# Rescheduling of the last key block in linear attention: split query normalisation, three-step context normalisation, and moved bias adds and copies across the engines

A Trainium2 kernel in raw Bass, reviewed for correctness before it was run.

## The reference

~~~python
import numpy as np
import jax
import jax.numpy as jnp
def _softmax(x, axis=-1):
    return jax.nn.softmax(x, axis=axis)
def _gelu(x):
    return jax.nn.gelu(x, approximate=True)
def _silu(x):
    return jax.nn.silu(x)
def _sigmoid(x):
    return jax.nn.sigmoid(x)
def _layernorm(x, axis=-1, eps=1e-05):
    m = jnp.mean(x, axis=axis, keepdims=True)
    v = jnp.var(x, axis=axis, keepdims=True)
    return (x - m) / jnp.sqrt(v + eps)
def _scatter_add(tgt, idx, src, axis=0):
    return tgt.at[idx].add(src)
def _segment_sum(src, seg, n):
    return jax.ops.segment_sum(src, seg, n)
kernel_name = 'mk_adaln_d1_jaxref_r4_f38356'
def setup_inputs(seed: int=0):
    np.random.seed(seed)
    _w = jnp.asarray
    def _L0_attn_setup():
        import jax, jax.numpy as jnp
        import numpy as np
        HEADS = 16
        DIM_HEAD = 64
        SCALE = DIM_HEAD ** (-0.5)
        key = jax.random.key(seed)
        k1, k2, k3 = jax.random.split(key, 3)
        B, N, D = (4, 1024, 256)
        inner = HEADS * DIM_HEAD
        x = jax.random.normal(k1, (B, N, D), dtype=jnp.float32)
        w_qkv = jax.random.normal(k2, (D, 3 * inner), dtype=jnp.float32) * D ** (-0.5)
        w_out = jax.random.normal(k3, (inner, D), dtype=jnp.float32) * inner ** (-0.5)
        b_out = jnp.zeros((D,), dtype=jnp.float32)
        return {'x': x, 'w_qkv': w_qkv, 'w_out': w_out, 'b_out': b_out}
    _L0_attn_in = _L0_attn_setup()
    def _L0_ffn_setup():
        import jax, jax.numpy as jnp
        import numpy as np
        B, S, F, E, K = (4, 256, 256, 8, 2)
        H = 4 * F
        key = jax.random.key(seed)
        ks = jax.random.split(key, 7)
        def xavier(k, shape):
            fan_in, fan_out = (shape[-2], shape[-1])
            scale = jnp.sqrt(6.0 / (fan_in + fan_out))
            return jax.random.uniform(k, shape, jnp.float32, -scale, scale)
        return {'x': jax.random.normal(ks[0], (B, S, F), jnp.float32), 'Wg': xavier(ks[1], (F, E)), 'bg': jnp.zeros((E,), jnp.float32), 'W1': xavier(ks[2], (E, F, H)), 'b1': jnp.zeros((E, H), jnp.float32), 'W2': xavier(ks[3], (E, H, F)), 'b2': jnp.zeros((E, F), jnp.float32)}
    _L0_ffn_in = _L0_ffn_setup()
    _L0_c = _w((lambda *s: np.random.randn(*s).astype(np.float32) * 0.05)(1, 256))
    _L0_wmod = _w((lambda *s: np.random.randn(*s).astype(np.float32) * 0.05)(256, 6 * 256) * 256 ** (-0.5))
    _d = {'L0_attn_x': _L0_attn_in['x'], 'L0_attn_w_qkv': _L0_attn_in['w_qkv'], 'L0_attn_w_out': _L0_attn_in['w_out'], 'L0_attn_b_out': _L0_attn_in['b_out'], 'L0_ffn_Wg': _L0_ffn_in['Wg'], 'L0_ffn_bg': _L0_ffn_in['bg'], 'L0_ffn_W1': _L0_ffn_in['W1'], 'L0_ffn_b1': _L0_ffn_in['b1'], 'L0_ffn_W2': _L0_ffn_in['W2'], 'L0_ffn_b2': _L0_ffn_in['b2'], 'L0_c': _L0_c, 'L0_wmod': _L0_wmod}
    _x0 = _d['L0_attn_x']
    _d['L0_attn_x'] = jax.random.normal(jax.random.fold_in(jax.random.key(seed), 1), (1, 4096, 256), dtype=_x0.dtype)
    del _x0
    return _d
def reference(L0_attn_x, L0_attn_w_qkv, L0_attn_w_out, L0_attn_b_out, L0_ffn_Wg, L0_ffn_bg, L0_ffn_W1, L0_ffn_b1, L0_ffn_W2, L0_ffn_b2, L0_c, L0_wmod):
    def _L0_attn_ref(x, w_qkv, w_out, b_out):
        import jax, jax.numpy as jnp
        import numpy as np
        HEADS = 16
        DIM_HEAD = 64
        SCALE = DIM_HEAD ** (-0.5)
        B, N, D = x.shape
        inner = HEADS * DIM_HEAD
        qkv = x @ w_qkv
        q, k, v = jnp.split(qkv, 3, axis=-1)
        def to_heads(t):
            return t.reshape(B, N, HEADS, DIM_HEAD).transpose(0, 2, 1, 3)
        q, k, v = (to_heads(q), to_heads(k), to_heads(v))
        q = jax.nn.softmax(q * SCALE, axis=-1)
        k = jax.nn.softmax(k, axis=-2)
        context = jnp.einsum('bhnd,bhne->bhde', q, k)
        out = jnp.einsum('bhde,bhnd->bhne', context, v)
        out = out.transpose(0, 2, 1, 3).reshape(B, N, inner)
        return out @ w_out + b_out
    def _L0_ffn_ref(x, Wg, bg, W1, b1, W2, b2):
        import jax, jax.numpy as jnp
        import numpy as np
        B, S, F, E, K = (4, 256, 256, 8, 2)
        H = 4 * F
        gate_probs = jax.nn.softmax(x @ Wg + bg, axis=-1)
        k = K
        _, top_idx = jax.lax.top_k(gate_probs, k)
        expert_mask = jax.nn.one_hot(top_idx, gate_probs.shape[-1], dtype=gate_probs.dtype).sum(-2)
        selected = gate_probs * expert_mask
        selected = selected / (selected.sum(-1, keepdims=True) + 1e-08)
        h = jax.nn.gelu(jnp.einsum('bsf,efh->bseh', x, W1) + b1)
        expert_out = jnp.einsum('bseh,ehf->bsef', h, W2) + b2[None, None]
        return jnp.einsum('bsef,bse->bsf', expert_out, selected)
    x = L0_attn_x
    mod = (_silu(L0_c) @ L0_wmod).reshape(L0_c.shape[0], 6, 1, -1)
    sa, ca, ga, sb, cb, gb = (mod[:, 0], mod[:, 1], mod[:, 2], mod[:, 3], mod[:, 4], mod[:, 5])
    ga = (2 * (ga >= 0) - 1) * jnp.maximum(jnp.abs(ga), 0.25)
    gb = (2 * (gb >= 0) - 1) * jnp.maximum(jnp.abs(gb), 0.25)
    h = _layernorm(x, axis=-1) * (1 + ca) + sa
    x = x + ga * _L0_attn_ref(h, L0_attn_w_qkv, L0_attn_w_out, L0_attn_b_out)
    h = _layernorm(x, axis=-1) * (1 + cb) + sb
    x = x + gb * _L0_ffn_ref(h, L0_ffn_Wg, L0_ffn_bg, L0_ffn_W1, L0_ffn_b1, L0_ffn_W2, L0_ffn_b2)
    return x
_drawn_inputs = setup_inputs
def setup_inputs(seed=0):
    import zlib
    import numpy as np
    out = dict(_drawn_inputs(seed))
    spreads = {'L0_attn_b_out': (0.0, 0.32),
     'L0_ffn_bg': (0.0, 0.504),
     'L0_ffn_b1': (0.0, 0.512),
     'L0_ffn_b2': (0.0, 0.417)}
    factors = {}
    for name, (base, spread) in spreads.items():
        noise = np.random.default_rng([zlib.crc32(name.encode()), seed]).standard_normal(out[name].shape)
        drawn = base * np.exp(spread * noise) if base else spread * noise
        out[name] = jnp.asarray(drawn.astype(out[name].dtype))
    for name, factor in factors.items():
        out[name] = (out[name] * factor).astype(out[name].dtype)
    return out
~~~

## The kernel before

This version passed the check below.

Parts that the change does not touch are left out, as marked.

~~~python
from contextlib import ExitStack
import concourse.bass as bass
from concourse import mybir
F32 = mybir.dt.float32
F32R = mybir.dt.float32r
BF16 = mybir.dt.bfloat16
F16 = mybir.dt.float16
I32 = mybir.dt.int32
ALU = mybir.AluOpType
ACT = mybir.ActivationFunctionType
AX = mybir.AxisListType.X
P = 128
N = 4096
D = 256
C = D // P
HD = 1024
J = HD // P
DH = 64
TILES = N // P
HALF = N // 2
WHOLE = 12582912.0
ST = 4
SBN = TILES // ST
STOK = ST * P
E = 8
FH = 1024
M = FH // P
GT = 16
GROUPS = TILES // GT
PAIRS = TILES // 2
CH = 4
CHUNKS = TILES // CH
GCH = GT // CH
HB = 3
KR = 4
BT = 384
BI = BT // P
COLS = N // P
META = E + 2
ROW = D + META
MAXB = 128
UNITS = 5
EPS = 1e-5
SCALE = DH ** -0.5
BIG = 3.0e38
def bc(ap, axis, shape):
    return ap.unsqueeze(axis).to_broadcast(shape)
class Link:
    def __init__(self, eng, sem):
        self.eng, self.sem, self.base, self.n = eng, sem, 0, 0
    def link(self, ins):
        self.n += 1
        ins.then_inc(self.sem, 1)
        self.eng.wait_ge(self.sem, self.base + self.n)
    def link_apart(self, ins, turn):
        self.link(ins)
        self.eng.sem_inc(turn, 1)
# ... lines 58 to 67 left out
def adaln_block(nc, x, w_qkv, w_out, b_out, Wg, bg, W1, b1, W2, b2, cvec, wmod, out):
    ctx = ExitStack()
    with ctx:
        def sb(name, shape, dt, stack=ctx, side=None):
            return stack.enter_context(nc.sbuf_tensor(name, shape, dt, side=side))
        def sem(name):
            return ctx.enter_context(nc.semaphore(name))
        ps = ctx.enter_context(nc.psum_tensor("ps", [P, 8, 512], F32))
# ... lines 76 to 203 left out
        xrows = nc.dram_tensor("xrows", [N + BT, ROW], F32).ap()
# ... lines 205 to 217 left out
        s_bgr = sem("s_bgr")
        s_wvT = sem("s_wvT")
        s_wvTc = sem("s_wvTc")
        s_wmod = [sem(f"s_wmod{i}") for i in range(2)]
        s_mod = sem("s_mod")
# ... lines 223 to 226 left out
        s_wlk = sem("s_wlk")
        s_x = [sem(f"s_xin{i}") for i in range(SBN)]
        s_kev = sem("s_kev")
        s_gate = sem("s_gate")
        s_ln = sem("s_ln")
        s_xn = sem("s_xn")
        s_xt = sem("s_xt")
        s_hhi = sem("s_hhi")
        s_hlo = sem("s_hlo")
        s_hlo0 = sem("s_hlo0")
        s_modg = sem("s_modg")
        s_kt = sem("s_kt")
        s_nm = sem("s_nm")
        s_ke = sem("s_ke")
        s_al = sem("s_al")
        s_kT = sem("s_kT")
        s_ctx = sem("s_ctx")
        s_acc = sem("s_acc")
        s_q = sem("s_q")
        s_qs = sem("s_qs")
        s_qe = sem("s_qe")
        s_qr = sem("s_qr")
        s_qn = sem("s_qn")
        s_ctxn = sem("s_ctxn")
        s_zero = sem("s_zero")
        s_cw = sem("s_cw")
        s_cwc = sem("s_cwc")
        s_fold = sem("s_fold")
        s_foldr = sem("s_foldr")
        s_at = sem("s_at")
        s_x1 = sem("s_x1")
        s_xo = [sem(f"s_xo{i}") for i in range(CHUNKS)]
        s_bo = sem("s_bo")
        s_xr = sem("s_xr")
        s_wts = sem("s_wts")
        s_rT = sem("s_rT")
        s_rTc = sem("s_rTc")
        s_lg = sem("s_lg")
        s_lgs = sem("s_lgs")
# ... lines 266 to 304 left out
        s_turn_pe = sem("s_turn_pe")
        s_turn_act = sem("s_turn_act")
        s_turn_pool = sem("s_turn_pool")
        s_dve = sem("s_dve")
        s_pool = sem("s_pool")
        FOUR = 4
        ONE = 1
        THREE = 3
        DMA3 = 48
        CONSTS = 8
        IOTAS = 5
        KT, TR, CX = 4, 6, 7
        LN_OF = (0, 1, 1, 2, 2, 3, 3, 3)
        KN = SBN * J
        LAST = KN - J
        DONE = J - 2
        AT, IX, RT, LG = 0, 3, 4, 6
        AHEAD = 3
        RK0 = GT * E
        MA, MB, MG, MW = 4, 5, 4, 6
        XTB, Y0, Y2 = 4, 6, 3
        XT0 = (4, 6, 0)
        x_t = x.rearrange("a (t p) d -> p (a t) d", p=P)
        out_t = out[0:N, :].rearrange("(t p) d -> p t d", p=P)
        def xt_bank(s, c):
            return (TR, CX)[c] if s == 1 else 2 + c if s == 0 else c
        def three_terms(pairs):
            ops = [(a, b) for (ah, al), (bh, bl) in pairs for a, b in ((ah, bh), (ah, bl), (al, bh))]
            return [(a, b, i == 0, i == len(ops) - 1) for i, (a, b) in enumerate(ops)]
        def products(n):
            if n >= LAST + 2:
                return (n - 2,)
            if n == LAST + 1:
                return (n - 3, n - 2)
            return (n - 4, n - 3) if n >= 4 and n % 2 == 0 else ()
        def paired(m):
            return m < LAST
        def after(eng, sem_, count):
            if count > 0:
# ... lines 344 to 361 left out
        def _(sp):
# ... lines 363 to 366 left out
            sp.dma_start(b1_rows[:, :], b1.rearrange("e (m p) -> (e m) p", p=P)).then_inc(s_c, 16)
            sp.dma_start(x_all[:, 0:ST, :], x_t[:, 0:ST, :]).then_inc(s_x[0], 16)
            wmod_t = wmod.rearrange("(c p) n -> p c n", p=P)
            sp.dma_start(wmod_sb[:, :, 0:2 * D], wmod_t[:, :, 0:2 * D]).then_inc(s_wmod[0], 16)
# ... lines 371 to 374 left out
            for s in (1, 2):
                sp.dma_start(x_all[:, s * ST:(s + 1) * ST, :], x_t[:, s * ST:(s + 1) * ST, :]).then_inc(s_x[s], 16)
            sp.dma_start(wqk_raw[:, :, HD:2 * HD], wqk_t[:, :, HD:2 * HD]).then_inc(s_wk, 16)
            sp.dma_start(wmod_sb[:, :, 2 * D:6 * D], wmod_t[:, :, 2 * D:6 * D]).then_inc(s_wmod[1], 16)
            sp.dma_start(bo_bc[:, :], b_out.partition_broadcast(P)).then_inc(s_small, 16)
            sp.dma_start(bg_bc[:, :], bg.partition_broadcast(P)).then_inc(s_small, 16)
            sp.dma_start(wg_raw[:, :, :], Wg.rearrange("(c p) e -> p c e", p=P)).then_inc(s_small, 16)
            for s in range(3, SBN):
                sp.dma_start(x_all[:, s * ST:(s + 1) * ST, :], x_t[:, s * ST:(s + 1) * ST, :]).then_inc(s_x[s], 16)
            sp.dma_start(wout_sb[:, :, :], w_out.rearrange("(j p) n -> p j n", p=P)).then_inc(s_fold_in, 16)
            sp.wait_ge(s_ctx, KN - J)
            sp.dma_start(wv_raw[:, :, :], w_qkv[:, 2 * HD:3 * HD].rearrange("(c p) n -> p c n", p=P)).then_inc(s_fold_in, 16)
            sp.wait_ge(s_ctx, KN)
            sp.wait_ge(s_acc, KN)
            sp.wait_ge(s_qn, TILES)
            sp.wait_ge(s_al, KN)
            def load_weights(e):
                sp.dma_start(w1_raw[:, :, :], W1[e, :, :].rearrange("(c p) n -> p c n", p=P)).then_inc(s_w1raw, 16)
                sp.dma_start(w2_raw[:, :, :], W2[e, :, :].rearrange("(m p) n -> p m n", p=P)).then_inc(s_w2raw, 16)
            def store_x1(c):
                sp.wait_ge(s_x1, (c + 1) * CH)
                sp.dma_start(out_t[:, c * CH:(c + 1) * CH, :], x_all[:, c * CH:(c + 1) * CH, :]).then_inc(s_xo[c], 16)
            xrows_t = xrows[0:N, :].rearrange("(t p) d -> p t d", p=P)
            def store_rows(c):
                sp.wait_ge(s_x1, (c + 1) * CH)
                sp.dma_start(xrows_t[:, c * CH:(c + 1) * CH, 0:D], x_all[:, c * CH:(c + 1) * CH, :]).then_inc(s_xr, 16)
            def store_weights(g):
                sp.wait_ge(s_wts, g + 1)
# ... lines 403 to 425 left out
        def _(pool):
# ... lines 427 to 438 left out
                      allow_small_or_imprecise_dtypes=True).then_inc(s_const, 1)
            pool.iota(list_next[:, :], pattern=[[N, E]], base=0, channel_multiplier=0,
                      allow_small_or_imprecise_dtypes=True).then_inc(s_const, 1)
            pool.memset(ctx_acc[:, :, :], 0.0).then_inc(s_const, 1)
            def w_low_k(c):
                pool.wait_ge(s_whqk, 2 * C + c + 1)
                pool.tensor_tensor(wqk_lo[:, c, HD:2 * HD], wqk_raw[:, c, HD:2 * HD], wqk_hi[:, c, HD:2 * HD].bitcast(F32), ALU.subtract).then_inc(s_wlk, 1)
            for c in range(C):
                w_low_k(c)
            def h_lo(s, c):
                pool.wait_ge(s_hhi, s * C + (c + 1))
                pool.tensor_tensor(h_q[:, s % HB, 1, c, :], h_all[:, c, s * STOK:(s + 1) * STOK], h_q[:, s % HB, 0, c, :].bitcast(F32), ALU.subtract).then_inc(s_hlo, 1)
            def q_norm(s, i):
                pool.wait_ge(s_qr, s * ST + (i + 1))
                after(pool, s_ctx, (s - 1) * J)
                pool.tensor_tensor(q_n[:, s % 2, i, :].rearrange("p (h d) -> p h d", d=DH),
                                   q_exp[:, i % 2, :].rearrange("p (h d) -> p h d", d=DH),
                                   bc(q_rec[:, i % 2, :], 2, [P, 2 * J, DH]), ALU.mult).then_inc(s_qn, 1)
            for s in range(-1, SBN - 1):
                q_norm(s + 1, 0)
                if s + 2 < SBN:
                    for c in range(C):
                        h_lo(s + 2, c)
                for i in range(1, ST):
                    q_norm(s + 1, i)
            pool.wait_ge(s_ctx, KN)
            pool.wait_ge(s_acc, KN)
            pool.wait_ge(s_al, KN)
            pool.wait_ge(s_fold, 1)
            pool.iota(token_of[:, :], pattern=[[P, TILES]], base=-HALF, channel_multiplier=1,
                      allow_small_or_imprecise_dtypes=True).then_inc(s_iota, 1)
            pool.iota(iota_lo[:, :], pattern=[[1, P]], base=0, channel_multiplier=0,
                      allow_small_or_imprecise_dtypes=True).then_inc(s_iota, 1)
# ... lines 472 to 488 left out
            for i in range(BI):
                pool.indirect_dma_start(listed[:, i, :], None, xrows[:, :],
                                        bass.IndirectOffsetOnAxis(ap=ids[:, i:i + 1], axis=0)).then_inc(s_row0[i], 16)
            pool.wait_ge(s_counts, 1)
# ... lines 493 to 495 left out
            for i in range(BI):
                pool.indirect_dma_start(listed[:, i, :], None, xrows[:, :],
                                        bass.IndirectOffsetOnAxis(ap=ids[:, BI + i:BI + i + 1], axis=0)).then_inc(s_rows, 16)
            pool.wait_ge(s_idxr, 2)
# ... lines 500 to 510 left out
            def scatter(col, gv, size):
# ... lines 512 to 515 left out
                for i in range(size):
                    pool.wait_ge(s_y, gv * 3 + (i + 1 + THREE))
                    pool.sem_inc(s_turn_pool, 1)
                    pool.indirect_dma_start(out[:, :], bass.IndirectOffsetOnAxis(ap=y_id[:, i:i + 1], axis=0),
                                            y[:, i if size == 3 else BI + i, :], None, compute_op=ALU.add).then_inc(s_added, 16)
                pool.reg_add(u, u, size)
            at = pool.alloc_register("at_pool")
# ... lines 523 to 552 left out
        def _(act):
            act.sem_inc(s_gelu, FOUR)
            def h_hi(s, c):
                act.wait_ge(s_xt, s * C + (c + 1))
                if c == 0 and s >= HB:
                    act.wait_ge(s_kt, (s - HB + 1) * J)
# ... lines 559 to 567 left out
            def norm_x(s, tiles=range(ST)):
# ... lines 569 to 574 left out
                if ST - 1 in tiles:
                    last.then_inc(s_xn, 1)
            def q_e(s, i):
                act.wait_ge(s_qs, s * ST + (i + 1))
                act.activation(q_exp[:, i % 2, :], q_exp[:, i % 2, :], ACT.Exp, scale=SCALE).then_inc(s_qe, 1)
            def k_ev(n):
                act.wait_ge(s_kT, n + 1)
                after(act, s_ctx, n - KR + 1)
                act.activation(k_tok[:, n % KR, :, :].rearrange("p t e -> p (t e)"), ps[:, TR, :], ACT.Copy).then_inc(s_kev, 1)
            def k_e(n):
                s, j = divmod(n, J)
                act.wait_ge(s_nm, n + 1)
                after(act, s_kT, n - 1)
# ... lines 588 to 592 left out
            act.activation(silu_t[:, :], silu_c[:, :], ACT.Exp, scale=-1.0).then_inc(s_silu_e, 1)
            def w_high(half, c):
                col = slice(half * 512, (half + 1) * 512)
                act.activation(wqk_hi[:, c, col], wqk_raw[:, c, col], ACT.Copy).then_inc(s_whqk, 1)
            act.wait_ge(s_wq[0], 16)
            w_high(0, 0)
# ... lines 599 to 602 left out
            w_high(1, 1)
            act.wait_ge(s_modr, 1)
            for c in range(C):
                h_hi(0, c)
            act.wait_ge(s_wk, 16)
            for c in range(C):
                act.activation(wqk_hi[:, c, HD:2 * HD], wqk_raw[:, c, HD:2 * HD], ACT.Copy).then_inc(s_whqk, 1)
            q_e(0, 0)
            norm_x(1)
            q_e(0, 1)
            act.wait_ge(s_mod, 2)
            act.activation(gate_raw[:, :, :].rearrange("p k d -> p (k d)"), ps[:, MG, :], ACT.Copy).then_inc(s_modg, 1)
            for c in range(C):
                h_hi(1, c)
            q_e(0, 2)
            for n in range(KN):
                s, j = divmod(n, J)
                k_e(n)
                if n:
                    k_ev(n - 1)
                if s + 2 < SBN:
                    if j < 2:
                        norm_x(s + 2, range(2 * j, 2 * j + 2))
                    elif j == 3:
                        for c in range(C):
                            h_hi(s + 2, c)
                if j % 2 == 0:
                    if j and s + 1 < SBN:
                        q_e(s + 1, j // 2 - 1)
                    elif not j:
                        q_e(s, ST - 1)
                if s == SBN - 1 and j in (6, 7):
                    half = j - 6
                    act.wait_ge(s_wvT, half + 1)
                    act.activation(wvT[:, 4 * half:4 * half + 4, :].rearrange("p j f -> p (j f)"),
                                   ps[:, 2 * half:2 * half + 2, :].rearrange("p b f -> p (b f)"), ACT.Copy).then_inc(s_wvTc, 1)
            k_ev(KN - 1)
            for b in range(4):
                act.wait_ge(s_cw, b + 1)
                act.activation(cw[:, 2 * b:2 * b + 2, :].rearrange("p j d -> p (j d)"), ps[:, b, :], ACT.Copy).then_inc(s_cwc, 1)
            def w_part(par, n):
                if n < 2:
                    act.activation(w1_hi[par][:, n, :], w1_raw[:, n, :], ACT.Copy).then_inc(s_whi, 1)
                else:
                    m = slice((n - 2) * 4, (n - 2) * 4 + 4)
                    act.activation(w2_hi[par][:, m, :], w2_raw[:, m, :], ACT.Copy).then_inc(s_whi, 1)
            def copy_T(q):
                act.wait_ge(s_rT, q + 1)
                after(act, s_lg, q - 1)
                act.activation(x1T[:, q % 2, :], ps[:, RT + q % 2, :], ACT.Copy).then_inc(s_rTc, 1)
            def soft(g):
                act.wait_ge(s_lgs, g + 1)
                act.activation(probs[:, :, :], logit[:, :, :], ACT.Exp).then_inc(s_pe, 1)
            def lo_hot(c, ks=range(2)):
                g, cc = divmod(c, GCH)
                act.wait_ge(s_lohi, g + 1)
                after(act, s_idx, c - GCH + 1)
# ... lines 660 to 702 left out
            def expert(e, par, three, two, last):
                def rows_block(size, parts):
                    T = size * P
# ... lines 706 to 712 left out
                    for k in range(M // 2):
                        act.wait_ge(s_f1, gv * 4 + (k + 1))
                        for m in (2 * k, 2 * k + 1):
                            src = ps[:, k, (m % 2) * T:(m % 2 + 1) * T] if size == 2 else ps[:, m % 4, 0:T]
                            ins = act.activation(hid[:, m, 0:T], src, ACT.Gelu_apprx_tanh, bias=b1_col[:, e, m:m + 1])
                        ins.then_inc(s_gelu, 1)
                        act.wait_ge(s_gelu, gv * 4 + (k + 1 + FOUR))
                        m = slice(2 * k, 2 * k + 2)
                        act.activation(hid_hi[:, m, 0:T], hid[:, m, 0:T], ACT.Copy).then_inc(s_hidhi, 1)
                    if parts:
                        act.wait_ge(s_w2raw, (e + 2) * 16)
# ... lines 724 to 734 left out
        def _(dve):
# ... lines 736 to 770 left out
            def ln_finish(sbs):
# ... lines 772 to 774 left out
                ln_shift(sbs)
            def q_a(s, i):
                n = s * ST + i
                dve.wait_ge(s_q, n + 1)
# ... lines 779 to 782 left out
                dve.tensor_tensor(q_exp[:, i % 2, :].rearrange("p (h d) -> p h d", d=DH), q,
                                  bc(q_max[:, i % 2, :], 2, [P, 2 * J, DH]), ALU.subtract).then_inc(s_qs, 1)
            def q_b(s, i):
                dve.wait_ge(s_qe, s * ST + (i + 1))
                link(dve.tensor_reduce(q_sum[:, i % 2, :], q_exp[:, i % 2, :].rearrange("p (h d) -> p h d", d=DH), AX, ALU.add))
                dve.reciprocal(q_rec[:, i % 2, :], q_sum[:, i % 2, :]).then_inc(s_qr, 1)
            def w_low(n):
                dve.wait_ge(s_whqk, n + 1)
# ... lines 791 to 802 left out
            link(dve.tensor_tensor(silu_c[:, :], silu_c[:, :], silu_t[:, :], ALU.mult))
            dve.tensor_copy(silu_b[:, :, :], bc(silu_c[:, :], 2, [P, C, P])).then_inc(s_silu, 1)
            link(ln_stats(range(ST)))
            ln_finish((0,))
# ... lines 807 to 810 left out
            link(dve.tensor_copy(modc[:, 0:2, :].rearrange("p k c -> p (k c)"), ps[:, MA, 0:2 * C]))
            dve.tensor_scalar(modc[:, 1, :], modc[:, 1, :], 1.0, None, ALU.add).then_inc(s_modr, 1)
            w_low(2)
            w_low(3)
# ... lines 815 to 827 left out
            def gate_mod():
                dve.wait_ge(s_modc, 1)
                link(dve.tensor_scalar(modc[:, 3, :], modc[:, 3, :], 1.0, None, ALU.add))
                dve.tensor_copy(shift_b[:, :, :], bc(modc[:, 2, :], 2, [P, C, P]))
                dve.wait_ge(s_small, 48)
                dve.tensor_tensor(wg_mod[:, :, :], wg_raw[:, :, :], bc(modc[:, 3, :], 2, [P, C, E]), ALU.mult).then_inc(s_wgm, 1)
            def gate_size():
                dve.wait_ge(s_modg, 1)
                dve.tensor_scalar(gate_s[:, :, :], gate_raw[:, :, :], 0.0, 2.0, ALU.is_ge, ALU.mult)
                link(dve.tensor_scalar(gate_m[:, :, :], gate_raw[:, :, :], -1.0, None, ALU.mult))
                link(dve.tensor_tensor(gate_m[:, :, :], gate_m[:, :, :], gate_raw[:, :, :], ALU.max))
            def gate_sign():
                link(dve.tensor_scalar(gate_m[:, :, :], gate_m[:, :, :], 0.25, None, ALU.max))
                link(dve.scalar_tensor_tensor(gates[:, :, :], gate_s[:, :, :], 1.0, gate_m[:, :, :], ALU.subtract, ALU.mult))
                dve.wait_ge(s_small, 48)
                dve.tensor_tensor(bo_bc[:, :], bo_bc[:, :], gates[:, 0, :], ALU.mult).then_inc(s_gate, 1)
            def extra(n):
                if n in (1, 3):
# ... lines 846 to 854 left out
                if n in (9, 11, 13):
                    t = 5 * ST + (n // 2 - 4) * ST
                    link(ln_stats(range(t, t + ST)))
                if n == 15:
                    ln_var((5, 6, 7))
                if n == 17:
                    ln_root((5, 6, 7))
                    ln_root((5, 6, 7))
                if n == 19:
                    ln_root((5, 6, 7))
                    ln_shift((5, 6, 7))
                if n == 21:
                    gate_size()
                if n == 23:
                    gate_sign()
                if n == 57:
                    gate_mod()
            def k_m(n):
                s, j = divmod(n, J)
                dve.wait_ge(s_kt, n + 1)
                after(dve, s_al, n - J + 1)
                link(dve.tensor_reduce(k_blk[:, j:j + 1], ps[:, KT + n % 2, :], AX, ALU.max, negate=True))
                dve.tensor_tensor(k_new[:, s % 2, j:j + 1], k_new[:, 1 - s % 2, j:j + 1], k_blk[:, j:j + 1], ALU.min).then_inc(s_nm, 1)
            def acc(n):
                s, j = divmod(n, J)
                dve.wait_ge(s_ctx, n - n % 2 + 2 if paired(n) else n + 1)
                dve.wait_ge(s_al, n + 1)
                after(dve, s_acc, n - J + 1)
                dve.scalar_tensor_tensor(ctx_acc[:, j, :], ctx_acc[:, j, :], k_alpha[:, s % 2, j:j + 1], ps[:, CX, (n % 2) * DH:(n % 2 + 1) * DH], ALU.mult, ALU.add).then_inc(s_acc, 1)
            def add_bias(t):
                dve.wait_ge(s_gate, 1)
                dve.wait_ge(s_xn, t // ST + 1)
                dve.tensor_tensor(x_all[:, t, :], x_all[:, t, :], bo_bc[:, :], ALU.add).then_inc(s_bo, 1)
            for n in range(KN):
                s, j = divmod(n, J)
                for m in products(n - 1):
                    acc(m)
                k_m(n)
                if n == 0:
                    q_b(0, 2)
                extra(n)
                if j % 2 and s >= 3:
                    add_bias((s - 3) * ST + j // 2)
                s_, i = (s + 1, j // 2 - 1) if j >= 2 else (s, ST - 1)
                if s_ < SBN:
                    if j % 2:
                        q_b(s_, i)
                    else:
                        q_a(s_, i)
                if s == SBN - 1 and j == 1:
                    dve.wait_ge(s_xt, SBN * C)
                    dve.memset(ctx_n[:, :, :], 0.0).then_inc(s_zero, 1)
                if j % 2 == 0 and s >= 5:
                    add_bias(s * ST + j // 2)
            def ctx_norm(first_j, end_j):
                js = slice(first_j, end_j)
                dve.wait_ge(s_acc, LAST + end_j)
                link(dve.tensor_reduce(k_sum[:, js], ctx_acc[:, js, :], AX, ALU.add))
                link(dve.reciprocal(k_rec[:, js], k_sum[:, js]))
                dve.wait_ge(s_zero, 1)
                for h in range(2):
                    r = slice(h * DH, (h + 1) * DH)
                    last = dve.tensor_tensor(ctx_n[r, js, r], ctx_acc[r, js, :], bc(k_rec[r, js], 2, [DH, end_j - first_j, DH]), ALU.mult)
                last.then_inc(s_ctxn, 1)
            acc(KN - 3)
            ctx_norm(0, DONE)
            acc(KN - 2)
            acc(KN - 1)
            ctx_norm(DONE, J)
            dve.wait_ge(s_kev, KN)
            dve.wait_ge(s_qn, TILES)
            dve.wait_ge(s_fold, 1)
            dve.tensor_tensor(fold[:, :, :], ps[:, 4:6, 0:D], bc(gates[:, 0, :], 1, [P, C, D]), ALU.mult).then_inc(s_foldr, 1)
            dve.wait_ge(s_bgp, 1)
            dve.tensor_tensor(bg_bc[:, :], bg_bc[:, :], ps[:, MW, 0:E], ALU.add)
            dve.wait_ge(s_wgm, 1)
            dve.tensor_tensor(wg_mod[:, :, :], wg_mod[:, :, :], bc(ps[:, MW, E:2 * E], 1, [P, C, E]), ALU.subtract).then_inc(s_bgr, 1)
            dve.wait_ge(s_bgr, 1)
            dve.memset(pad[:, :, :], 0.0).then_inc(s_pad, 1)
            dve.memset(chosen_bf[:, :, GT:GT + 1, :], 0.0)
            def stats(q):
                for t in (2 * q, 2 * q + 1):
                    last = dve.bn_stats(bn_s[:, t, :], x_all[:, t, :])
                last.then_inc(s_stat, 1)
            def gathered(q):
# ... lines 940 to 943 left out
            def residual(q):
                dve.wait_ge(s_at, q + 1)
                dve.tensor_tensor(x_all[:, 2 * q:2 * q + 2, :], ps[:, AT + q % 3, :].rearrange("p (i d) -> p i d", d=D),
                                  x_all[:, 2 * q:2 * q + 2, :], ALU.add).then_inc(s_x1, 2)
                if q % (GT // 2):
                    dve.wait_ge(s_x1, 2 * q)
# ... lines 950 to 958 left out
            def root(g):
                r = slice(g * GT, (g + 1) * GT)
                link(dve.tensor_scalar(bn_v[:, r], bn_a[:, r, 1], EPS, None, ALU.add))
                inverse_root(meta[:, r, E], bn_v[:, r], bn_i[:, r], bn_t[:, r])
                dve.scalar_tensor_tensor(meta[:, r, E + 1], bn_a[:, r, 0], -1.0, meta[:, r, E], ALU.mult, ALU.mult)
            shape = [P, GT, E]
            def scale(g):
# ... lines 966 to 970 left out
                link(dve.tensor_reduce(red[:, :], logit[:, :, :], AX, ALU.max))
                dve.tensor_tensor(logit[:, :, :], logit[:, :, :], bc(red[:, :], 2, shape), ALU.subtract).then_inc(s_lgs, 1)
                dve.wait_ge(s_lgs, g + 1)
            def first(g):
# ... lines 975 to 986 left out
            def weigh(g):
# ... lines 988 to 993 left out
                link(dve.reciprocal(red[:, :], red[:, :]))
                dve.tensor_tensor(meta[:, r, 0:E], cand[:, :, :], bc(red[:, :], 2, shape), ALU.mult).then_inc(s_wts, 1)
            def place(g):
                dve.wait_ge(s_rk, g + 1)
# ... lines 998 to 1006 left out
            def count_blocks():
# ... lines 1008 to 1015 left out
                link(dve.scalar_tensor_tensor(units[:, :], wide[:, :], -3.0, units[:, :], ALU.mult, ALU.add))
                dve.tensor_scalar(narrow[:, :], units[:, :], 1, None, ALU.arith_shift_right).then_inc(s_counts, 1)
            def hi_hot(c, ks=range(2)):
                g, cc = divmod(c, GCH)
# ... lines 1020 to 1025 left out
            def lo_hot(c, k):
# ... lines 1027 to 1030 left out
                last.then_inc(s_loD, 1)
            dve.wait_ge(s_bo, TILES)
            dve.wait_ge(s_const, CONSTS)
            for q in range(PAIRS):
# ... lines 1035 to 1114 left out
            def expert(e, par, three, two, last_expert):
# ... lines 1116 to 1121 left out
                def rows_block(size, parts):
                    T = size * P
# ... lines 1124 to 1141 left out
                    block_parts(gv + 1)
                    dve.wait_ge(s_added, now(dve, wide_u if size == 3 else narrow_u) * 16 + DMA3)
                    def rows_out(i):
                        dve.wait_ge(s_f2, gv * 3 + (i + 1 + THREE))
                        bank = Y2 if i == 2 else Y0 + i
                        slot = i if size == 3 else BI + i
                        link(dve.tensor_tensor(y[:, slot, :], ps[:, bank, 0:D], b2_bc[:, e, :], ALU.add))
                        dve.scalar_tensor_tensor(y[:, slot, :], y[:, slot, :], y_w[:, i, e:e + 1], gates[:, 1, :], ALU.mult, ALU.mult).then_inc(s_y, 1 if i < size - 1 else BI - i)
                    rows_out(0)
                    if parts:
# ... lines 1152 to 1167 left out
        def _(pe):
# ... lines 1169 to 1180 left out
            def x_T(s):
                pe.wait_ge(s_xn, s + 1)
                if s >= 2:
                    pe.wait_ge(s_qs, (s - 1) * ST + 1)
                for c in range(C):
                    for t in range(ST):
                        last = pe.transpose(ps[:, xt_bank(s, c), t * P:(t + 1) * P], xn[:, t, c * P:(c + 1) * P], ident[:, :])
                    last.then_inc(s_xt, 1)
            def q_mm(s, i, halves=(0, 1)):
                n = s * ST + i
# ... lines 1191 to 1212 left out
            for half, h_low, c, w_low in steps:
                if h_low:
                    pe.wait_ge(s_hlo0, c + 1)
                else:
                    pe.wait_ge(s_hhi, c + 1)
                    pe.wait_ge(s_wlqk, half * C + c + 1)
                w = (wqk_hi, wqk_lo)[w_low]
                last = pe.matmul(ps[:, half, :], h_q[:, 0, h_low, c, 0:P], w[:, c, half * 512:(half + 1) * 512],
                                 start=(h_low, c, w_low) == (0, 0, 0), stop=(h_low, c) == (1, C - 1))
            last.then_inc(s_q, 1)
# ... lines 1223 to 1237 left out
            def k_mm(n):
                s, j = divmod(n, J)
                after(pe, s_ke, n - 1)
                col = slice(HD + j * P, HD + (j + 1) * P)
                for w, a, st, sp_ in three_terms([((wqk_hi[:, c, col], wqk_lo[:, c, col]), (h_q[:, s % HB, 0, c, :], h_q[:, s % HB, 1, c, :])) for c in range(C)]):
                    last = pe.matmul(ps[:, KT + n % 2, :], w, a, start=st, stop=sp_)
                last.then_inc(s_kt, 1)
            def k_T(n):
                pe.wait_ge(s_ke, n + 1)
                if n == 0:
                    pe.wait_ge(s_hhi, 2 * C)
                after(pe, s_kev, n)
                for t in range(ST):
                    last = pe.transpose(ps[:, TR, t * P:(t + 1) * P], k_exp[:, n % 2, t * P:(t + 1) * P], ident[:, :])
                last.then_inc(s_kT, 1)
            def c_mm(n):
                s, j = divmod(n, J)
                if j == 0:
                    pe.wait_ge(s_qn, (s + 1) * ST)
                pe.wait_ge(s_kev, n + 1)
                after(pe, s_acc, n - n % 2 if paired(n) else n)
                for t in range(ST):
                    for h in range(2):
                        r = slice(h * DH, (h + 1) * DH)
                        last = pe.matmul(ps[r, CX, (n % 2) * DH:(n % 2 + 1) * DH], k_tok[:, n % KR, t, r], q_n[:, s % 2, t, j * P + h * DH:j * P + (h + 1) * DH],
                                         start=t == 0, stop=t == ST - 1, tile_position=(0, h * DH))
                if not paired(n):
                    last.then_inc(s_ctx, 1)
                elif n % 2:
                    last.then_inc(s_ctx, 2)
            for n in range(KN):
                s, j = divmod(n, J)
                k_mm(n)
                if n >= 1:
                    k_T(n - 1)
                for m in products(n):
                    c_mm(m)
                if s + 2 < SBN and j == 3:
                    x_T(s + 2)
                if s + 1 < SBN:
                    q_mm(s + 1, j // 2, (j % 2,))
                if s == SBN - 1 and j in (5, 6):
                    half = j - 5
                    if half == 0:
                        pe.wait_ge(s_qs, TILES)
                        pe.wait_ge(s_fold_in, 32)
                    for jj in range(4 * half, 4 * half + 4):
                        for c in range(C):
                            last = pe.transpose(ps[:, jj // 2, (jj % 2) * D + c * P:(jj % 2) * D + (c + 1) * P],
                                                wv_raw[:, c, jj * P:(jj + 1) * P], ident[:, :])
                    last.then_inc(s_wvT, 1)
            def out_weights(js):
                for j in js:
                    pe.wait_ge(s_ctxn, 1 if j < DONE else 2)
                    last = pe.matmul(ps[:, j // 2, (j % 2) * D:(j % 2 + 1) * D], ctx_n[:, j, :], wout_sb[:, j, :], start=True, stop=True)
                    if j % 2:
                        last.then_inc(s_cw, 1)
            k_T(KN - 1)
            c_mm(KN - 2)
            pe.wait_ge(s_wvTc, 2)
            pe.wait_ge(s_fold_in, 32)
            out_weights((0, 1))
            c_mm(KN - 1)
            out_weights(range(2, J))
            pe.wait_ge(s_kev, KN)
            for c in range(C):
                for j in range(J):
                    pe.wait_ge(s_cwc, j // 2 + 1)
                    last = pe.matmul(ps[:, 4 + c, 0:D], wvT[:, j, c * P:(c + 1) * P], cw[:, j, :], start=j == 0, stop=j == J - 1)
            last.then_inc(s_fold, 1)
            pe.wait_ge(s_wgm, 1)
            for c in range(C):
                pe.matmul(ps[:, MW, 0:E], shift_b[:, c, :], wg_raw[:, c, :], start=c == 0, stop=c == C - 1)
            pe.wait_ge(s_const, 4)
            for c in range(C):
                last = pe.matmul(ps[:, MW, E:2 * E], mean_w[:, :], wg_mod[:, c, :], start=c == 0, stop=c == C - 1)
            last.then_inc(s_bgp, 1)
            pe.wait_ge(s_foldr, 1)
            def attend(q):
# ... lines 1317 to 1323 left out
            def rows_T(q):
                pe.wait_ge(s_x1, 2 * q + 2)
                after(pe, s_rTc, q - 1)
                for i in range(2):
                    for c in range(C):
                        last = pe.transpose(ps[:, RT + q % 2, i * D + c * P:i * D + (c + 1) * P],
                                            x_all[:, 2 * q + i, c * P:(c + 1) * P], ident[:, :])
                last.then_inc(s_rT, 1)
            def logits(q):
                g, n = divmod(q, GT // 2)
                pe.wait_ge(s_rTc, q + 1)
                for i in range(2):
# ... lines 1336 to 1392 left out
            def expert(e, par, three, two, last_expert):
                def first(gv, size):
                    T = size * P
# ... lines 1396 to 1408 left out
                def second(gv, size, i, chunks):
# ... lines 1410 to 1418 left out
                    if M - 1 in chunks:
                        last.then_inc(s_f2, 1 if i < size - 1 else BI - i)
                pe.wait_ge(s_wlo, now(pe, w) + 1)
                pe.sem_inc(s_turn_pe, 1)
# ... lines 1423 to 1445 left out
_INS = ['L0_attn_x', 'L0_attn_w_qkv', 'L0_attn_w_out', 'L0_attn_b_out', 'L0_ffn_Wg', 'L0_ffn_bg', 'L0_ffn_W1',
        'L0_ffn_b1', 'L0_ffn_W2', 'L0_ffn_b2', 'L0_c', 'L0_wmod']
def kernel(**inputs):
# ... lines 1449 to 1454 left out
    for name in _INS:
        a = _np.ascontiguousarray(inputs[name])
        arrays[f"in_{name}"] = a
        args.append(nc.dram_tensor(f"in_{name}", a.shape, _mybir.dt.from_np(a.dtype), kind="ExternalInput").ap())
    args.append(nc.dram_tensor("out", (N + BT, D), _mybir.dt.float32, kind="ExternalOutput").ap())
# ... lines 1460 to 1463 left out
~~~

## The change

The change shortens the tail of the attention phase, where the engines wait on each other around the last eight context products. The last query tile is normalised in two head halves under a new semaphore `s_qh`, so products for heads 0-7 can start before heads 8-15 are ready. Context normalisation runs in three pieces (`EARLY`, `DONE`, `J`), so the output-weight matmuls begin while the last products still run. Work off the critical path, namely twelve bias adds, `gate_mod`, the `ctx_n` memset and the second `wvT` copy, moves later.

~~~diff
--- before.py
+++ after.py
@@ -246,8 +246,9 @@
         s_qs = sem("s_qs")
         s_qe = sem("s_qe")
         s_qr = sem("s_qr")
         s_qn = sem("s_qn")
+        s_qh = sem("s_qh")
         s_ctxn = sem("s_ctxn")
         s_zero = sem("s_zero")
         s_cw = sem("s_cw")
         s_cwc = sem("s_cwc")
@@ -316,9 +317,9 @@
         KT, TR, CX = 4, 6, 7
         LN_OF = (0, 1, 1, 2, 2, 3, 3, 3)
         KN = SBN * J
         LAST = KN - J
-        DONE = J - 2
+        EARLY, DONE = J - 4, J - 2
         AT, IX, RT, LG = 0, 3, 4, 6
         AHEAD = 3
         RK0 = GT * E
         MA, MB, MG, MW = 4, 5, 4, 6
@@ -450,11 +451,15 @@
                 pool.tensor_tensor(h_q[:, s % HB, 1, c, :], h_all[:, c, s * STOK:(s + 1) * STOK], h_q[:, s % HB, 0, c, :].bitcast(F32), ALU.subtract).then_inc(s_hlo, 1)
             def q_norm(s, i):
                 pool.wait_ge(s_qr, s * ST + (i + 1))
                 after(pool, s_ctx, (s - 1) * J)
-                pool.tensor_tensor(q_n[:, s % 2, i, :].rearrange("p (h d) -> p h d", d=DH),
-                                   q_exp[:, i % 2, :].rearrange("p (h d) -> p h d", d=DH),
-                                   bc(q_rec[:, i % 2, :], 2, [P, 2 * J, DH]), ALU.mult).then_inc(s_qn, 1)
+                split = s == SBN - 1 and i == ST - 1
+                for half in range(2) if split else (None,):
+                    hs = slice(half * J, (half + 1) * J) if split else slice(0, 2 * J)
+                    ins = pool.tensor_tensor(q_n[:, s % 2, i, :].rearrange("p (h d) -> p h d", d=DH)[:, hs, :],
+                                             q_exp[:, i % 2, :].rearrange("p (h d) -> p h d", d=DH)[:, hs, :],
+                                             bc(q_rec[:, i % 2, hs], 2, [P, hs.stop - hs.start, DH]), ALU.mult)
+                    ins.then_inc(s_qh if half == 0 else s_qn, 1)
             for s in range(-1, SBN - 1):
                 q_norm(s + 1, 0)
                 if s + 2 < SBN:
                     for c in range(C):
@@ -614,10 +619,23 @@
             act.activation(gate_raw[:, :, :].rearrange("p k d -> p (k d)"), ps[:, MG, :], ACT.Copy).then_inc(s_modg, 1)
             for c in range(C):
                 h_hi(1, c)
             q_e(0, 2)
+            def wv_half(half):
+                act.wait_ge(s_wvT, half + 1)
+                act.activation(wvT[:, 4 * half:4 * half + 4, :].rearrange("p j f -> p (j f)"),
+                               ps[:, 2 * half:2 * half + 2, :].rearrange("p b f -> p (b f)"), ACT.Copy).then_inc(s_wvTc, 1)
             for n in range(KN):
                 s, j = divmod(n, J)
+                if n == LAST:
+                    k_ev(n - 1)
+                    q_e(s, ST - 1)
+                    k_e(n)
+                    continue
+                if n == KN - 1:
+                    k_ev(n - 1)
+                    k_e(n)
+                    continue
                 k_e(n)
                 if n:
                     k_ev(n - 1)
                 if s + 2 < SBN:
@@ -630,14 +648,12 @@
                     if j and s + 1 < SBN:
                         q_e(s + 1, j // 2 - 1)
                     elif not j:
                         q_e(s, ST - 1)
-                if s == SBN - 1 and j in (6, 7):
-                    half = j - 6
-                    act.wait_ge(s_wvT, half + 1)
-                    act.activation(wvT[:, 4 * half:4 * half + 4, :].rearrange("p j f -> p (j f)"),
-                                   ps[:, 2 * half:2 * half + 2, :].rearrange("p b f -> p (b f)"), ACT.Copy).then_inc(s_wvTc, 1)
+                if n == KN - 2:
+                    wv_half(0)
             k_ev(KN - 1)
+            wv_half(1)
             for b in range(4):
                 act.wait_ge(s_cw, b + 1)
                 act.activation(cw[:, 2 * b:2 * b + 2, :].rearrange("p j d -> p (j d)"), ps[:, b, :], ACT.Copy).then_inc(s_cwc, 1)
             def w_part(par, n):
@@ -866,9 +882,9 @@
                 if n == 21:
                     gate_size()
                 if n == 23:
                     gate_sign()
-                if n == 57:
+                if n == 59:
                     gate_mod()
             def k_m(n):
                 s, j = divmod(n, J)
                 dve.wait_ge(s_kt, n + 1)
@@ -880,33 +896,8 @@
                 dve.wait_ge(s_ctx, n - n % 2 + 2 if paired(n) else n + 1)
                 dve.wait_ge(s_al, n + 1)
                 after(dve, s_acc, n - J + 1)
                 dve.scalar_tensor_tensor(ctx_acc[:, j, :], ctx_acc[:, j, :], k_alpha[:, s % 2, j:j + 1], ps[:, CX, (n % 2) * DH:(n % 2 + 1) * DH], ALU.mult, ALU.add).then_inc(s_acc, 1)
-            def add_bias(t):
-                dve.wait_ge(s_gate, 1)
-                dve.wait_ge(s_xn, t // ST + 1)
-                dve.tensor_tensor(x_all[:, t, :], x_all[:, t, :], bo_bc[:, :], ALU.add).then_inc(s_bo, 1)
-            for n in range(KN):
-                s, j = divmod(n, J)
-                for m in products(n - 1):
-                    acc(m)
-                k_m(n)
-                if n == 0:
-                    q_b(0, 2)
-                extra(n)
-                if j % 2 and s >= 3:
-                    add_bias((s - 3) * ST + j // 2)
-                s_, i = (s + 1, j // 2 - 1) if j >= 2 else (s, ST - 1)
-                if s_ < SBN:
-                    if j % 2:
-                        q_b(s_, i)
-                    else:
-                        q_a(s_, i)
-                if s == SBN - 1 and j == 1:
-                    dve.wait_ge(s_xt, SBN * C)
-                    dve.memset(ctx_n[:, :, :], 0.0).then_inc(s_zero, 1)
-                if j % 2 == 0 and s >= 5:
-                    add_bias(s * ST + j // 2)
             def ctx_norm(first_j, end_j):
                 js = slice(first_j, end_j)
                 dve.wait_ge(s_acc, LAST + end_j)
                 link(dve.tensor_reduce(k_sum[:, js], ctx_acc[:, js, :], AX, ALU.add))
@@ -915,13 +906,51 @@
                 for h in range(2):
                     r = slice(h * DH, (h + 1) * DH)
                     last = dve.tensor_tensor(ctx_n[r, js, r], ctx_acc[r, js, :], bc(k_rec[r, js], 2, [DH, end_j - first_j, DH]), ALU.mult)
                 last.then_inc(s_ctxn, 1)
+            def add_bias(t):
+                dve.wait_ge(s_gate, 1)
+                dve.wait_ge(s_xn, t // ST + 1)
+                dve.tensor_tensor(x_all[:, t, :], x_all[:, t, :], bo_bc[:, :], ALU.add).then_inc(s_bo, 1)
+            for n in range(KN):
+                s, j = divmod(n, J)
+                for m in products(n - 1):
+                    if n != LAST + 1:
+                        acc(m)
+                if n == LAST:
+                    q_a(s, ST - 1)
+                k_m(n)
+                if n == LAST:
+                    for m in products(n):
+                        acc(m)
+                    continue
+                if n == 0:
+                    q_b(0, 2)
+                extra(n)
+                if j % 2 and 3 <= s < SBN - 1:
+                    add_bias((s - 3) * ST + j // 2)
+                s_, i = (s + 1, j // 2 - 1) if j >= 2 else (s, ST - 1)
+                if s_ < SBN:
+                    if j % 2:
+                        q_b(s_, i)
+                    else:
+                        q_a(s_, i)
+                if s == SBN - 1 and j == 4:
+                    dve.wait_ge(s_xt, SBN * C)
+                    dve.memset(ctx_n[:, :, :], 0.0).then_inc(s_zero, 1)
+                if n == KN - 2:
+                    ctx_norm(0, EARLY)
+                if j % 2 == 0 and s == 5:
+                    add_bias(s * ST + j // 2)
             acc(KN - 3)
-            ctx_norm(0, DONE)
+            ctx_norm(EARLY, DONE)
             acc(KN - 2)
             acc(KN - 1)
             ctx_norm(DONE, J)
+            for t in range((SBN - 4) * ST, (SBN - 3) * ST):
+                add_bias(t)
+            for t in range((SBN - 2) * ST, TILES):
+                add_bias(t)
             dve.wait_ge(s_kev, KN)
             dve.wait_ge(s_qn, TILES)
             dve.wait_ge(s_fold, 1)
             dve.tensor_tensor(fold[:, :, :], ps[:, 4:6, 0:D], bc(gates[:, 0, :], 1, [P, C, D]), ALU.mult).then_inc(s_foldr, 1)
@@ -1251,10 +1280,14 @@
                     last = pe.transpose(ps[:, TR, t * P:(t + 1) * P], k_exp[:, n % 2, t * P:(t + 1) * P], ident[:, :])
                 last.then_inc(s_kT, 1)
             def c_mm(n):
                 s, j = divmod(n, J)
+                if n == LAST:
+                    pe.wait_ge(s_qh, 1)
                 if j == 0:
-                    pe.wait_ge(s_qn, (s + 1) * ST)
+                    pe.wait_ge(s_qn, (s + 1) * ST - (n == LAST))
+                if n == LAST + J // 2:
+                    pe.wait_ge(s_qn, TILES)
                 pe.wait_ge(s_kev, n + 1)
                 after(pe, s_acc, n - n % 2 if paired(n) else n)
                 for t in range(ST):
                     for h in range(2):
@@ -1267,12 +1300,17 @@
                     last.then_inc(s_ctx, 2)
             for n in range(KN):
                 s, j = divmod(n, J)
                 k_mm(n)
-                if n >= 1:
+                if n == LAST + 1:
+                    for m in products(n):
+                        c_mm(m)
                     k_T(n - 1)
-                for m in products(n):
-                    c_mm(m)
+                else:
+                    if n >= 1:
+                        k_T(n - 1)
+                    for m in products(n):
+                        c_mm(m)
                 if s + 2 < SBN and j == 3:
                     x_T(s + 2)
                 if s + 1 < SBN:
                     q_mm(s + 1, j // 2, (j % 2,))
@@ -1287,19 +1325,21 @@
                                                 wv_raw[:, c, jj * P:(jj + 1) * P], ident[:, :])
                     last.then_inc(s_wvT, 1)
             def out_weights(js):
                 for j in js:
-                    pe.wait_ge(s_ctxn, 1 if j < DONE else 2)
+                    pe.wait_ge(s_ctxn, 1 if j < EARLY else 2 if j < DONE else 3)
                     last = pe.matmul(ps[:, j // 2, (j % 2) * D:(j % 2 + 1) * D], ctx_n[:, j, :], wout_sb[:, j, :], start=True, stop=True)
                     if j % 2:
                         last.then_inc(s_cw, 1)
-            k_T(KN - 1)
-            c_mm(KN - 2)
-            pe.wait_ge(s_wvTc, 2)
+            pe.wait_ge(s_wvTc, 1)
             pe.wait_ge(s_fold_in, 32)
             out_weights((0, 1))
+            c_mm(KN - 2)
+            k_T(KN - 1)
+            out_weights((2, 3))
             c_mm(KN - 1)
-            out_weights(range(2, J))
+            pe.wait_ge(s_wvTc, 2)
+            out_weights(range(EARLY, J))
             pe.wait_ge(s_kev, KN)
             for c in range(C):
                 for j in range(J):
                     pe.wait_ge(s_cwc, j // 2 + 1)
~~~

## The check

The check is the build for the chip, then a run in the instruction-level simulator with its race detector on. The run must end, and the outputs must be finite and agree with the reference within bounds. The ways it can end:

A. it passes
B. a data race: two accesses to the same memory (SBUF, PSUM or DRAM) that nothing orders, a PSUM bank conflict among them
C. a semaphore race: a wait that different increments can meet, or an increment or clear that is not ordered with a wait and can change what the wait sees
D. deadlock or hang: instructions wait on each other for ever, whether the build finds the cycle, the simulator stops, or the run times out
E. NaN or inf turns up in an output or on the way
F. wrong values: finite, but they differ from the reference by more than the check allows
G. a read of memory that was never written or still holds another tile's data, or an access out of bounds
H. the build refuses the kernel: no space, an operand or instruction that the hardware rules do not allow, or a check of the builder such as low-precision accumulation
I. the chip stops the program with an error

## The review, before the run

Constants: KN = 64, LAST = 56, EARLY = 4, DONE = 6, J = 8, ST = 4.

**Work counts**
- `acc`: the pair 52, 53 moves from DVE trip 57 to the end of trip 56, and the skip `if n != LAST + 1` matches. Trip 58 takes 54, 55; trips 59-63 take 56-60; 61-63 follow the loop. The total is 64.
- `add_bias`: 0-15 and 20-23 run in the loop, then 16-19 and 24-31 after it. Each of the 32 tiles is added once, so `dve.wait_ge(s_bo, TILES)` is met.
- `q_e(7,3)`, `k_ev(55)` and `k_ev(62)` are each issued once. The `continue` branches drop nothing else visible; `extra(56)` shows no work.

**Split normalisation**
- Half 0 covers heads 0-7, which are columns 0-511 and products j = 0..3. It increments `s_qh`; half 1 and every unsplit call increment `s_qn`, still 32 in total.
- `c_mm(56)` waits `s_qh` 1 and `s_qn` 31. `c_mm(60)` waits `s_qn` 32 before it reads heads 8-15. The Pool write of half 1 is disjoint from the reads of products 56-59.
- The broadcast shape `hs.stop - hs.start` is 8 or 16, matching the slices.

**Deadlock, trip by trip**
- Trip 56: DVE `q_a(7,3)` needs `s_q` 32, which PE produced in trip 55. ACT `k_ev(55)` needs `k_T(55)`, which does not need `k_e(56)`. `acc(52)` and `acc(53)` need `s_ctx` 54 from PE trip 56, whose `s_acc` 52 came from DVE trip 55.
- Trip 57: `c_mm(54)` and `c_mm(55)` need `s_kev` 56 and `s_acc` 54, both from trip 56. `k_T(56)` then needs `s_ke` 57.
- Trip 62: `ctx_norm(0, EARLY)` waits `s_acc` 60, reached by `acc(59)` at the head of that trip. `wv_half(0)` needs `s_wvT` 1 from PE trip 61.
- Tail: `c_mm(62)` needs `k_ev(62)`, whose `k_T(62)` is in PE trip 63, and `s_acc` 62 from `acc(61)`. `k_T(63)` needs `k_e(63)`. `c_mm(63)` needs `k_ev(63)` and `acc(62)`. `wv_half(1)` needs only `s_wvT` 2 from trip 62. No cycle appears.

**PSUM banks**
- The Trainium skill's PSUM page says that two engines in one bank and quadrant collide even at different columns.
- CX: `c_mm(54)` and `c_mm(55)` wait `s_acc` 54, and unpaired products wait `s_acc` n, so no product overlaps an `acc` read.
- Banks 0 and 1 are overwritten after `s_wvTc` 1, because half 0 reads exactly `ps[:, 0:2, :]`. Banks 2 and 3 are overwritten after `s_wvTc` 2. The `cw` copies follow `s_cw` in bank order.
- TR: `k_T(n)` still waits `s_kev` n. Fold banks 4 and 5 still wait for `s_kev` 64.

**SBUF reuse**
- `k_tok` slots: `k_ev(n)` waits `s_ctx` n-3, and the reordered products satisfy this.
- `ctx_n`: the memset at trip 60 precedes the first normalisation at trip 62 through `s_zero`. `s_ctxn` steps 1, 2, 3 match the `EARLY`/`DONE` thresholds. DVE's later slices are disjoint from PE's reads.
- `wv_raw` may load slightly earlier relative to `k_T(56)`, but `k_exp` stays live until product 63, so it cannot be the buffer being replaced.
- `gate_mod` at trip 59 still precedes the `s_wgm` waits.

**Least trusted place**
Twelve `add_bias` calls now read `bo_bc` after `acc(63)`. Previously `s_acc` 64 implied that all bias adds were done, and SP starts `load_weights` on that value. If `bo_bc` shared bytes with a second-phase buffer, this would be a race. Its allocation is not shown. It is loaded alongside `bg_bc` and `wg_raw`, both used after the fold, so a lasting allocation is the likelier reading. `x_all` and `gates` are used in the second phase anyway.

**Numerics**
The same operations run on the same values; only their order across engines changes.

A 0.80, B 0.10, C 0.02, D 0.04, E 0.005, F 0.015, G 0.01, H 0.01, I 0.00

Forecast: A

## The result

The version passed the check. It also gave the right result on a Trainium2 chip.

## Which parts matter

Each of these was run through the same check:

- the change without its part at lines 884 to 920 (from `def add_bias(t):`) of the kernel before: deadlocked ("DeadlockException: Deadlock detected! / simulate(): machine quiescent with 26 timeline(s) still parked — deadlock: /   core 0 I-2749: parked on SemWait { wait: SyncWait { sync_type: semaphore, id: 157, ant_name: Some("s_cw"), wait_mode: sem_ge_imm, wait_value: Some(4), wait_reg: None }, receive_overhead_ns: 8 }")
- the change without its part at lines 1271 to 1301 (from `if n >= 1:`) of the kernel before: failed with a data race ("RaceCondition: Single-core race (core 0) / WRITE(xn) without proper synchronization with prior op READ(xn) which is PE instruction #1645, but this WRITE is only synchronized with PE instructions through #1640. / Prior Instruction I-9481 :  PE Matmult wait:S[s_ctxn]>=2 out=[dt.float32@ps_set+1536:[[4096, 128], [1, 256]]] in=[dt.float32@wout_sb_set+1536:[[2048, 128], [1, 256]], dt.float32@xn_set+768:[[1024, 128], [1, 128]]] start_tensor_calc=True stop_tensor_calc=True tile_size=(128, 128) tile_position=(0, 0) ")

## Why

**What the two left-out runs decide.** Both touch the count of `s_ctxn`. DVE now raises it three times: `ctx_norm(0, EARLY)`, `ctx_norm(EARLY, DONE)` and `ctx_norm(DONE, J)`. PE waits on `1 if j < EARLY else 2 if j < DONE else 3`.

Without the DVE part, lines 884 to 920 of the kernel before come back. By the hunk headers they run from `def add_bias(t):` through `ctx_norm(0, DONE)`. In that build DVE has two `ctx_norm` calls, so `s_ctxn` ends at 2.

PE, inside `out_weights(range(EARLY, J))`, finishes j = 4 and 5, raises `s_cw` for the third time, and then needs `s_ctxn` 3 at j = 6. ACT, in its `cw` loop, waits `act.wait_ge(s_cw, b + 1)` with b = 3. The tool printed `s_cw` with `wait_value: Some(4)`, which fits this count. PE's own wait is not printed.

Without the PE part, the threshold falls back to `1 if j < DONE else 2` while DVE raises three times. The reported read is at `wout_sb_set+1536` and `xn_set+768`. 1536 is 6 × 256 and 768 is 6 × 128, so it is `out_weights` at j = 6, waiting `s_ctxn` 2. The second increment covers only slices 4 and 5, so `ctx_norm(DONE, J)` may still be writing slices 6 and 7. The writing instruction is not printed, but this write fits.

The code explains why j = 4 and 5 were not named. The old tail places them after `c_mm(KN - 1)`, which waits `s_acc` 63. `acc(KN - 2)` supplies that count, and it stands after `ctx_norm(EARLY, DONE)` on DVE. Four matmuls (j = 2 to 5) lie between product 63 and j = 6, which fits the gap from #1640 to #1645.

**`ctx_n` and `xn`.** The message shows that `ctx_n` uses the bytes of `xn`. The moved memset keeps `dve.wait_ge(s_xt, SBN * C)`, so all transposes of `xn` are done first. At trip 60 `k_m(60)` on DVE has also waited for `s_kt` 61, which PE raises after its last `x_T` in trip 43, so the later place does not weaken that order.

**Last query tile.** Half 0 raises `s_qh` and half 1 raises `s_qn`. Product 56 waits `s_qh` 1 and `s_qn` 31; product 60 waits `pe.wait_ge(s_qn, TILES)`. If half 0 raised `s_qn` instead, the count of 32 would be met before heads 8-15 were written (not run).

**PSUM banks 0 to 3.** `wv_half(0)` reads banks 0 and 1, and `out_weights` for j = 0 to 3 writes those banks after `s_wvTc` 1. Banks 2 and 3 wait for `s_wvTc` 2. `wv_half(1)` stands behind `k_ev(KN - 1)` on ACT, which needs `k_T(KN - 1)`. PE issues that transpose before `pe.wait_ge(s_wvTc, 2)`. The opposite order would be a cycle (not run).

**CX bank.** `c_mm` keeps `after(pe, s_acc, n - n % 2 if paired(n) else n)`. The moved `acc(52)` and `acc(53)` still precede products 54 and 55.

**Not settled.** The late `add_bias` calls read `bo_bc` after `s_acc` reaches 64, which is one of the counts SP waits for before later loads. The check found no race there, but the allocation is not shown. No run isolates the query split, the ACT reordering or the moved bias adds.

## On a chip

This version also gave the right result on a Trainium2 chip, though no count of runs is shown. The Trainium skill's page "PSUM — Partial Sum Buffer" says that engines colliding in one bank and quadrant raise an error and corrupt data. One correct run covers only the timings it met, so the lasting protection of banks 0 to 3 and CX is the semaphore waits in the code.

## The review in hindsight

The forecast was right. The deciding step was "`s_ctxn` steps 1, 2, 3 match the `EARLY`/`DONE` thresholds". The two left-out runs break exactly that pairing, one from each side: a deadlock when DVE gives too few increments, a race when PE asks for too few. The counts for `acc`, `s_qn` and `s_wvTc` were worked with numbers. For `wv_half(1)` the review named only its own wait, `s_wvT` 2, and did not say that it stands behind `k_ev(63)` on ACT and so needs `k_T(63)`; the printed order satisfies this.

There is a larger gap. The review treated `ctx_n` as a buffer of its own, while the tool message shows it lying on `xn`. The allocation is left out above, so that could not be read directly. The visible line `dve.wait_ge(s_xt, SBN * C)` in front of the memset was a hint, since `s_xt` counts the PE transposes that read `xn`. Moving the memset later kept it safe, but the review closed `ctx_n` without saying why that wait is there.

Its least trusted place, `bo_bc` read after `s_acc` 64, gave no fault. The doubt was reasonable, because the old order implied the bias adds were done at that count and the new one does not.

## What to carry to other kernels

When one signalled step is split into more pieces, list each increment with the slices it covers, then list each waiter's threshold against that list. The runs above show two ways to fail: too few increments leaves the waiter parked, and a threshold left one low lets the reader in before the last piece is written. A deadlock report may name a semaphore further down the chain, as `s_cw` did for `s_ctxn`, so trace back to the count that came up short.
